# A change to a kernel

A Trainium2 kernel in raw Bass. Each change is traced through the code before it is run; then its result is given, and at the end why.

## The inputs

From the reference program:

~~~python
kernel_name = 'mk_flamingo_gated_d1_seqx_r4_bbd7c3'
~~~

The reference program's inputs, by name, type and shape:

~~~text
x: float32 [8, 256, 256]
ctx_1024: float32 [8, 120, 256]
g_xattn: float32 [1]
g_ffn: float32 [1]
L0_xattn_Wq: float32 [256, 256]
L0_xattn_bq: float32 [256]
L0_xattn_Wk: float32 [256, 256]
L0_xattn_bk: float32 [256]
L0_xattn_Wv: float32 [256, 256]
L0_xattn_bv: float32 [256]
L0_ffn_router_w: float32 [8, 256]
L0_ffn_gate_w: float32 [8, 704, 256]
L0_ffn_up_w: float32 [8, 704, 256]
L0_ffn_down_w: float32 [8, 256, 704]
~~~

## The kernel

This version passes the check below. Parts that the changes do not touch are left out, as marked.

~~~python
from contextlib import ExitStack
import concourse.bass as bass
from concourse import mybir
F32 = mybir.dt.float32
F32R = mybir.dt.float32r
BF16 = mybir.dt.bfloat16
I32 = mybir.dt.int32
U32 = mybir.dt.uint32
ALU = mybir.AluOpType
ACT = mybir.ActivationFunctionType
AX_X = mybir.AxisListType.X
P = 128
B, S, H = 8, 256, 256
K = 120
N = B * S
E, I = 8, 704
C = H // P
TB = S // P
# ... lines 19 to 25 stand in the diff
LAST = I - (CI - 1) * P
HALF = I // 2
GU = C * 2 * I
SIDE = I + LAST
ROW = SIDE + I
SPLIT = 3
THIRD = 4
RAW = 2
G = 336
BL = (G + P - 1) // P
BLOCK = tuple(min(P, G - P * k) for k in range(BL))
SIZES = (2 * P, 2 * P + 16, G)
FULL = BL - 1
MORE = (N - 1) // G
NP = E + MORE
NT = E * BL
NX = MORE * BL
# ... lines 43 to 49 left out
def flamingo_moe(nc, x, ctxT, g_x, g_f, WqT, WkT, Wv, bv, WrT, Wgu, Wd, WdL, out):
    with ExitStack() as stack:
        def sb(name, shape, dt=F32):
            return stack.enter_context(nc.sbuf_tensor(name, shape, dt))
        def sem(name):
            return stack.enter_context(nc.semaphore(name))
        rows = nc.dram_tensor("x1_rows", (N + 1, H), F32, kind="Internal").ap()
        raw_gu = sb("raw_gu", [P, RAW, GU])
        both = sb("both", [P, C * B * K + CI * H])
        ctx_sb = both[:, 0:C * B * K].rearrange("p (c n) -> p c n", c=C)
        raw_d = both[:, C * B * K - CI * H:].rearrange("p (r c n) -> p r c n", r=2, c=CI)
        wgu = sb("wgu", [P, SPLIT * 2 * C * ROW + LAST], F32R)
        wd = sb("wd", [P, SPLIT, CI, 2, H], F32R)
# ... lines 63 to 71 left out
        tri = sb("tri", [P, P], BF16)
        ones_b = sb("ones_b", [P, P], BF16)
        iota_p = sb("iota_p", [P, 1])
        iota_lo = sb("iota_lo", [P, P], BF16)
# ... lines 76 to 81 stand in the diff
        A = sb("A", [P, C, B, K + E])
        V_all = sb("V_all", [P, B * H])
        xin = sb("xin", [P, NTOK, H])
        mv1 = sb("mv1", [P, NTOK, 2])
        rs1 = sb("rs1", [P, NTOK])
        nm1 = sb("nm1", [P, NTOK])
        nwt = sb("nwt", [P, 3, NT])
# ... lines 89 to 93 left out
        cnt = sb("cnt", [P, 4, E])
        over = sb("over", [P, 1])
        slot = sb("slot", [P, NTOK])
        base = sb("base", [P, NTOK])
        slot_i = sb("slot_i", [P, 3, NTOK], I32)
        used = sb("used", [P, 1], I32)
        tokens = sb("tokens", [P, E], I32)
        r3 = sb("r3", [P, NTOK, 3, 2], BF16)
        picked = sb("picked", [P, 2, NT])
        stat = sb("stat", [P, 2, NT])
        table = sb("table", [P, NT], I32)
# ... lines 105 to 107 left out
        with ExitStack() as early:
# ... lines 109 to 116 left out
            x1 = sb_early("x1", [P, 2, TB, H])
# ... lines 118 to 122 left out
        def part(room, start, *dims):
            size = 1
            for d in dims:
                size *= d
            names = " ".join("abc"[:len(dims)])
            view = room[:, start:start + size]
            if len(dims) > 1:
                view = view.rearrange(f"p ({names}) -> p {names}", **dict(zip("abc", dims)))
            return view, start + size
        quiet = x1[:, 0, 0, :].bitcast(BF16)
        free_c = both[:, 0:C * B * K]
        def sorting(columns):
            ohhi, _ = part(free_c[:, 0:NTOK * columns // 2].bitcast(BF16), 0, NTOK, columns)
            at = NTOK * columns // 2
            ohlo, _ = part(free_c[:, at:at + NTOK * P // 2].bitcast(BF16), 0, NTOK, P)
            at += NTOK * P // 2
            uv, _ = part(free_c[:, at:at + NTOK * columns].bitcast(BF16), 0, NTOK, 2 * columns)
            return ohhi, ohlo, uv
        def raw_of(j, c):
            return raw_gu[:, j % RAW, 2 * I * c:2 * I * (c + 1)].rearrange("p (o s n) -> p s o n", o=2, s=2)
        def start_of(j, w_part, c):
            return ((j % SPLIT * 2 + w_part) * C + c) * ROW
        def halves(j, w_part, c):
            start = start_of(j, w_part, c)
            both_sides = wgu[:, start:start + 2 * SIDE].rearrange("p (s i) -> p s i", s=2)
            return both_sides[:, :, 0:I].rearrange("p s (o n) -> p s o n", o=2)
        def tails(j, w_part):
            start = start_of(j, w_part, 0)
            return wgu[:, start:start + C * ROW].rearrange("p (c n) -> p c n", c=C)[:, :, I:SIDE]
        def raw_tails(j):
            return raw_gu[:, j % RAW].rearrange("p (c n) -> p c n", c=C)[:, :, 2 * I - LAST:2 * I]
# ... lines 154 to 156 left out
        ohhi, ohlo, uv = sorting(NT)
        ohhi_x, ohlo_x, uv_x = sorting(NX)
        V, at = part(V_all, 0, SLOTS, W)
        prob, at = part(V_all, at, 2 * TB, KB)
        sr, at = part(V_all, at, NTOK, E)
        vr, at = part(V_all, at, NTOK, E)
        mean_w, at = part(V_all, at, P)
        rsel, _ = part(V_all[:, 0:NTOK * 3 * NT].bitcast(BF16), 0, NTOK, 6 * NT)
        sg, _ = part(V_all, NTOK * 3 * NT, 2, G)
        free_m = MT[:].rearrange("p c n -> p (c n)")
        lg, at = part(free_m, 0, NTOK, E)
        top, at = part(free_m, at, NTOK, E)
# ... lines 169 to 175 stand in the diff
        unread = xn[:, 0]
        sums = sum2[:, 0]
        off = sum2[:, 1]
        free_q = wqT[:].rearrange("p c n -> p (c n)")
        rk, at = part(free_q, 0, NTOK, E)
        rem, at = part(free_q, at, NTOK, 2, 2)
        beyond, at = part(free_q, at, E, MORE)
        xg, at = part(free_x, 0, SEATS * BL, H)
        xh, at = part(free_a, 0, BL, H)
        slot_f, at = part(free_a, at, NTOK)
        slot_h, _ = part(free_a[:, at:at + NTOK // 2].bitcast(BF16), 0, NTOK)
        at += NTOK // 2
        apart, at = part(free_a, at, THIRD, P)
        tabf, at = part(free_a, at, NT)
        tab2, at = part(free_a, at, NT)
        free_r = raw_gu[:, 0, :]
        iota_x, _ = part(free_r[:, 0:NX * NTOK // 2].bitcast(BF16), 0, NTOK, NX)
        at = NX * NTOK // 2
        past, at = part(free_r, at, NTOK, MORE)
        turns, at = part(free_r, at, NTOK)
        own, at = part(free_r, at, NTOK, E)
        place, at = part(free_r, at, NTOK)
        away, at = part(free_r, at, NTOK)
        far, at = part(free_r, at, NTOK)
        far_h, _ = part(free_r[:, at:at + NTOK // 2].bitcast(BF16), 0, NTOK)
        at += NTOK // 2
        rsel_x, _ = part(free_r[:, at:at + NTOK * 3 * NX].bitcast(BF16), 0, NTOK, 6 * NX)
        at += NTOK * 3 * NX
        tabx, at = part(free_r, at, 2, NX)
        iota_k, at = part(free_r, at, MORE, 1)
        done, at = part(free_r, at, MORE, E)
        ends, at = part(free_r, at, 3, E)
        ex_f, at = part(free_r, at, MORE)
        def seat(j, k):
            return xg[0:BLOCK[k], (j % SEATS) * BL + k, :]
        def index(j, k):
            if j < E:
                return table[0:BLOCK[k], BL * j + k:BL * j + k + 1]
            return table_x[0:BLOCK[k], BL * (j - E) + k:BL * (j - E) + k + 1]
        def moment(j, k, n):
            if j < E:
                return stat[0:BLOCK[k], n, BL * j + k:BL * j + k + 1]
            return stat_x[0:BLOCK[k], n, BL * (j - E) + k:BL * (j - E) + k + 1]
        ps = stack.enter_context(nc.psum_tensor("ps", [P, 8, 512], F32))
        d_x = [sem(f"d_x{i}") for i in range(B)]
        d_wv, d_bv, d_wr, d_g = sem("d_wv"), sem("d_bv"), sem("d_wr"), sem("d_g")
        d_ctx = [sem("d_ctx0"), sem("d_ctx1")]
# ... lines 223 to 229 stand in the diff
        t_v, v_v = sem("t_v"), sem("v_v")
        t_a, a_a = sem("t_a"), sem("a_a")
        v_wqx, t_wqbk = sem("v_wqx"), sem("t_wqbk")
        v_chain, v_quiet = sem("v_chain"), sem("v_quiet")
# ... lines 234 to 237 left out
        v_x1, v_aggr, a_sum, a_var = sem("v_x1"), sem("v_aggr"), sem("a_sum"), sem("a_var")
        d_row = [sem("d_row0"), sem("d_row1")]
        d_zrow = sem("d_zrow")
# ... lines 241 to 246 left out
        v_rsel, t_stat, v_stat = sem("v_rsel"), sem("t_stat"), sem("v_stat")
        v_sort = sem("v_sort")
        t_rk, v_lo, t_tab, v_tab = sem("t_rk"), sem("v_lo"), sem("t_tab"), sem("v_tab")
        d_gath = [[sem(f"d_gath{r}_{k}") for k in range(FULL)] for r in range(SEATS)]
# ... lines 251 to 255 left out
        t_gu, a_sg, v_h = sem("t_gu"), sem("a_sg"), sem("v_h")
        a_hT, v_hT = sem("a_hT"), sem("v_hT")
        t_y, v_out, t_y3, v_out3 = sem("t_y"), sem("v_out"), sem("t_y3"), sem("v_out3")
        v_used, v_over, p_more, v_more, t_more, v_where = sem("v_used"), sem("v_over"), sem("p_more"), sem("v_more"), sem("t_more"), sem("v_where")
# ... lines 260 to 270 stand in the diff
            else:
                eng.wait_ge(p_ld, j + 1 if j < SPLIT else j - (E - SPLIT) + 1)
        def load_of(j):
            return (j, 1) if j < E else (E + (j - E) % RAW, (j - E) // RAW + 1)
# ... lines 275 to 284 left out
        def count(eng, j):
            return eng.value_load(tokens[0:1, j:j + 1], min_val=0, max_val=N) if j < E else None
# ... lines 287 to 300 left out
        def third(eng, name, n_tokens, run, left_out=None):
# ... lines 302 to 324 left out
        def guess(eng, chain, var, t):
            ve, y = nwt[:, 0, t], nwt[:, 1, t]
            chain(eng.tensor_scalar(ve, var, EPS, None, ALU.add))
            return eng.tensor_scalar(y.bitcast(I32), ve.bitcast(I32), -0.5, float(MAGIC), ALU.mult, ALU.add)
# ... lines 329 to 337 left out
        def newton_fused(eng, chain, mean, rs, nm, t):
            ve, y, a = nwt[:, 0, t], nwt[:, 1, t], nwt[:, 2, t]
            for step in range(3):
                chain(eng.tensor_tensor(a, y, y, ALU.mult))
                chain(eng.scalar_tensor_tensor(out=a, in0=a, scalar=-0.5, in1=ve, op0=ALU.mult, op1=ALU.mult))
                chain(eng.scalar_tensor_tensor(out=rs if step == 2 else y, in0=a, scalar=1.5, in1=y, op0=ALU.add, op1=ALU.mult))
            return eng.scalar_tensor_tensor(out=nm, in0=mean, scalar=-1.0, in1=rs, op0=ALU.mult, op1=ALU.mult)
        ALL = slice(0, NTOK)
        OWN = 3
        FIRST, HERE = slice(0, 2 * TB), slice(2 * TB, TB * (OWN + 1))
        AWAY = slice(TB * (OWN + 1), NTOK)
# ... lines 349 to 353 left out
        def _(sp):
            def ap(t, c):
                return t.rearrange("(c p) n -> p c n", c=c)
            for c in range(C):
                sp.dma_start(wkT[:, c, :], WkT[P * c:P * c + P, :]).then_inc(d_wq[c], 16)
            xv = x.rearrange("b (t p) h -> b p t h", p=P)
            sp.dma_start(xin[:, 0:TB, :], xv[0]).then_inc(d_x[0], 16)
            sp.dma_start(wv[:, :, 0:H], ap(Wv, C)).then_inc(d_wv, 16)
            for b in range(2, B):
                sp.dma_start(xin[:, TB * b:TB * b + TB, :], xv[b]).then_inc(d_x[b], 16)
                if b == 2:
                    sp.dma_start(wrT[:], ap(WrT, C)).then_inc(d_wr, 16)
                    sp.dma_start(wrl[:], WrT[H - 1:H, :].to_broadcast([P, E])).then_inc(d_wr, 16)
            def load_gu(j, of):
# ... lines 368 to 374 stand in the diff
            def load_d(j, of, tail):
                if j == SPLIT:
                    sp.wait_ge(a_xhT, 1)
                elif j:
                    before = j if j < SPLIT else j - 1
                    if before > HAND_D:
                        sp.wait_ge(a_hd, before - HAND_D)
                    low_d_done(sp, before - 1)
                place = raw_d[:, room_d(j)]
                sp.dma_start(place[:, 0:CI - 1].rearrange("p c n -> p (c n)"), of).then_inc(d_d[load_of(j)[0]], 16)
                for start in (0, LAST):
                    sp.dma_start(place[start:start + LAST, CI - 1, :], tail).then_inc(d_d[load_of(j)[0]], 16)
            load_d(0, Wd[0], WdL[0])
            load_gu(0, Wgu[0])
# ... lines 389 to 394 stand in the diff
                load_gu(e, Wgu[e])
                load_d(e, Wd[e], WdL[e])
            sp.wait_ge(v_used, 1)
            sizes = [count(sp, j) for j in range(E)]
            def run(j):
                if j == E:
                    sp.wait_ge(v_where, 2)
                sp.wait_ge(a_hg, j - RAW + 1 - HAND_GU)
                e = sp.value_load(expert_x[0:1, j - E:j - E + 1], min_val=0, max_val=E - 1)
# ... lines 404 to 406 left out
            surplus(sp, "sp", run)
            def sent(r):
                def both_of(first):
                    third(sp, "sp", sizes[r + SEATS], lambda: sp.wait_ge(d_scat[r], 16 * (first + BL)),
                          lambda: sp.wait_ge(d_scat[r], 16 * (first + FULL)))
                if r + SEATS < E:
                    third(sp, "sp", sizes[r], lambda: both_of(BL), lambda: both_of(FULL))
                else:
                    third(sp, "sp", sizes[r], lambda: sp.wait_ge(d_scat[r], 16 * BL),
                          lambda: sp.wait_ge(d_scat[r], 16 * FULL))
# ... lines 417 to 419 left out
        def _(pool):
# ... lines 421 to 427 left out
            for make in kinds:
                make().then_inc(k_pool, 1)
            fl = dict(allow_small_or_imprecise_dtypes=True)
            pool.wait_ge(k_pool, 5)
            pool.affine_select(out=ident[:], in_=ident[:], compare_op=ALU.not_equal, fill=1.0, base=0,
                               pattern=[[-1, P]], channel_multiplier=1).then_inc(k_pool, 1)
            pool.affine_select(out=tri[:], in_=tri[:], compare_op=ALU.is_gt, fill=0.0, base=0,
                               pattern=[[1, P]], channel_multiplier=-1).then_inc(k_pool, 1)
            pool.iota(iota_p[:], pattern=[[0, 1]], base=0, channel_multiplier=1, **fl).then_inc(k_pool, 1)
# ... lines 437 to 442 stand in the diff
                    pool.wait_ge(a_hg, j + 1 - HAND_GU)
                raw, hi, lo = raw_of(j, c), halves(j, 0, c), halves(j, 1, c)
                for n in range(pieces):
                    where = (slice(None), n // 2, n % 2) if pieces > 1 else slice(None)
                    pool.tensor_tensor(lo[where], raw[where], hi[where].bitcast(F32), ALU.subtract)
                if c == C - 1:
                    pool.tensor_tensor(tails(j, 1), raw_tails(j), tails(j, 0).bitcast(F32), ALU.subtract).then_inc(p_lg, 1)
            def low_gu(j, pieces):
                for c in range(C):
                    low_gu_chunk(j, c, pieces)
            def low_d(j, pieces):
                if j >= HAND_D:
                    pool.wait_ge(a_hd, j + 1 - HAND_D)
                raw = raw_d[:, room_d(j)]
                for c in range(0, CI, CI // pieces):
                    some = slice(c, c + CI // pieces)
                    ins = pool.tensor_tensor(wd[:, j % SPLIT, some, 1, :], raw[:, some, :],
                                             wd[:, j % SPLIT, some, 0, :].bitcast(F32), ALU.subtract)
                ins.then_inc(p_ld, 1)
            linked = [0]
            def link(ins):
                linked[0] += 1
                ins.then_inc(p_chain, 1)
                pool.wait_ge(p_chain, linked[0])
# ... lines 467 to 469 left out
            pool.tensor_scalar(V[96:P], bvb[96:P].unsqueeze(1).to_broadcast([P - 96, SLOTS, W]), tgn[96:P, 0:1], None,
                               ALU.mult).then_inc(p_vb, 1)
# ... lines 472 to 474 left out
            def own_d(e):
                pool.wait_ge(d_d[e], 48)
                link(pool.tensor_copy(wd[:, e % SPLIT, :, 0, :], raw_d[:, room_d(e)]))
                low_d(e, 3)
            def own_gu(e):
                pool.wait_ge(d_gu[e], 16)
                for c in range(C):
                    pool.tensor_copy(halves(e, 0, c), raw_of(e, c))
                link(pool.tensor_copy(tails(e, 0), raw_tails(e)))
                low_gu(e, 4)
# ... lines 485 to 492 stand in the diff
            link(pool.tensor_tensor(rem[:, :, 0], mv2[:], r3[:, :, 0], ALU.subtract))
            link(pool.tensor_copy(r3[:, :, 1], rem[:, :, 0]))
            link(pool.tensor_tensor(rem[:, :, 1], rem[:, :, 0], r3[:, :, 1], ALU.subtract))
            pool.tensor_copy(r3[:, :, 2], rem[:, :, 1]).then_inc(p_r3, 1)
            for par in range(2):
                pool.wait_ge(d_row[par], 16 * (B // 2))
            pool.wait_ge(d_zrow, 16)
            pool.wait_ge(v_tab, 1)
            def fetch(j, k, signal):
                pool.indirect_dma_start(
                    out=seat(j, k), out_offset=None, in_=rows,
                    in_offset=bass.IndirectOffsetOnAxis(ap=index(j, k), axis=0)).then_inc(signal, 16)
            def send(j, k, signal):
# ... lines 506 to 509 left out
                pool.indirect_dma_start(
                    out=out, out_offset=bass.IndirectOffsetOnAxis(ap=index(j, k), axis=0),
                    in_=seat(j, k), in_offset=None, bounds_check=N - 1,
                    oob_is_err=False).then_inc(signal, 16)
            def sent(r):
                def both_of(first):
                    third(pool, "pool", sizes[r + SEATS], lambda: pool.wait_ge(d_scat[r], 16 * (first + BL)),
                          lambda: pool.wait_ge(d_scat[r], 16 * (first + FULL)))
                if r + SEATS < E:
                    third(pool, "pool", sizes[r], lambda: both_of(BL), lambda: both_of(FULL))
                else:
                    third(pool, "pool", sizes[r], lambda: pool.wait_ge(d_scat[r], 16 * BL),
                          lambda: pool.wait_ge(d_scat[r], 16 * FULL))
            def gather_full(j):
                r = j % SEATS
                if j >= SEATS:
                    third(pool, "pool", sizes[j - SEATS], lambda: pool.wait_ge(d_scat[r], 16 * BL),
# ... lines 527 to 529 left out
            def gather_rest(j):
                if j == 0:
                    pool.wait_ge(v_used, 1)
                sizes.append(count(pool, j))
                third(pool, "pool", sizes[j], lambda: fetch(j, FULL, d_rest[j % SEATS]))
            def scatter_full(j):
                for k in range(FULL):
                    send(j, k, d_scat[j % SEATS])
            def scatter_rest(j):
                third(pool, "pool", sizes[j], lambda: send(j, FULL, d_scat[j % SEATS]))
            sizes = []
# ... lines 541 to 546 stand in the diff
            low_d(SPLIT - 1, 1)
            gather_rest(AHEAD)
            for j in range(1, E - AHEAD):
                gather_full(j + AHEAD)
# ... lines 551 to 553 left out
                gather_rest(j + AHEAD)
                scatter_rest(j - 1)
            for j in range(E - AHEAD - 1, E):
                scatter_full(j)
# ... lines 558 to 564 stand in the diff
                    for r in range(SEATS):
                        sent(r)
                if j >= E + SEATS:
                    pool.wait_ge(d_more_out, 16 * BL * (j - SEATS - E + 1))
                for k in range(BL):
                    fetch(j, k, d_more_in)
                low_gu(j, 1)
                low_d(j, 1)
                for k in range(BL):
# ... lines 574 to 576 left out
        def _(act):
            rv = rows[0:N].rearrange("(b t p) h -> b p t h", p=P, t=TB)
# ... lines 579 to 586 left out
            act.dma_start(bvb[:, 0:H], bv.to_broadcast([P, H])).then_inc(d_bv, 16)
# ... lines 588 to 594 left out
            def norm1(i):
# ... lines 596 to 601 left out
                for k in range(TB):
                    t = TB * i + k
                    ins = act.activation(xn[:, i % 2, k, 0:H - 1], xin[:, t, 0:H - 1], ACT.Identity,
                                         scale=rs1[:, t:t + 1], bias=nm1[:, t:t + 1])
                ins.then_inc(a_xn, 1)
            def scored(q):
                n, m = q // 2, q % 2
                act.wait_ge(t_a, q + 1)
# ... lines 610 to 616 left out
            def exps(i):
                act.wait_ge(v_max, i + 1)
                if i >= 2:
                    act.wait_ge(t_t2, i - 1)
                    act.wait_ge(v_x1, i - 1)
                for k in range(TB):
                    t, at = TB * i + k, TB * (i % 2) + k
                    ins = act.activation(prob[:, at, 0:K], scores_of(i)[:, k, 0:K], ACT.Exp, scale=-1.0,
                                         bias=negmax[:, t:t + 1], accum_out=prob[:, at, K:KB])
                ins.then_inc(a_exp, 1)
            def turned2(i):
# ... lines 628 to 630 left out
                act.activation(pT[:], ps[0:KB, 3, 0:S], ACT.Copy).then_inc(a_pT, 1)
# ... lines 632 to 639 left out
            def high_gu(j, part, parts):
                c = part * C // parts
                some = slice(None) if parts == C else slice(part % 2, part % 2 + 1)
                high(raw_of(j, c)[:, some], halves(j, 0, c)[:, some])
                if part == parts - 1:
                    high(raw_tails(j), tails(j, 0)).then_inc(a_hg, 1)
            def high_d(j, part, parts):
                size = CI // parts
                some = slice(size * part, size * (part + 1))
# ... lines 649 to 651 left out
            def statistics(i):
                n, t = 3 * (i - B + 2), slice(TB * i, TB * i + TB)
                act.wait_ge(v_x1, i + 1)
                if n:
                    act.wait_ge(a_var, 1)
                for k in range(TB):
                    ins = act.activation(unread[:, k, :], x1[:, i % 2, k, :], ACT.Identity, accum_out=sums[:, k:k + 1])
                ins.then_inc(a_sum, 1)
# ... lines 660 to 663 left out
                for k in range(TB):
                    ins = act.activation(unread[:, k, :], x1[:, i % 2, k, :], ACT.Square, bias=off[:, k:k + 1], accum_out=sums[:, k:k + 1])
                ins.then_inc(a_sum, 1)
# ... lines 667 to 683 left out
            act.activation(tg[:], ps[:, 7, 0:2], ACT.Tanh, scale=float(H)).then_inc(a_tg, 1)
# ... lines 685 to 696 left out
            for i in range(B):
                turned2(i)
                if i:
                    act.wait_ge(v_x1, i)
                    act.dma_start(rv[i - 1], x1[:, (i - 1) % 2]).then_inc(d_row[(i - 1) % 2], 16)
                if i + 3 < B:
                    norm1(i + 3)
                if i + 1 < B:
                    exps(i + 1)
# ... lines 706 to 714 stand in the diff
                act.activation(apart[:, t, :], iota_lo[:], ACT.Abs, scale=-1.0, bias=slot_f[:, t:t + 1]).then_inc(a_off, 1)
            for t in range(THIRD):
                act.wait_ge(a_off, t + 1)
                ins = act.activation(ohlo[:, t, :], apart[:, t, :], ACT.Relu, scale=-1.0, bias=1.0)
            ins.then_inc(a_lo, 1)
            split_first_gu(1)
            act.wait_ge(d_d[SPLIT - 1], 48)
            high_d(SPLIT - 1, 0, 1)
            split_first_gu(SPLIT - 1)
            def gathered(j, k):
# ... lines 725 to 728 left out
                if j >= E:
                    act.wait_ge(d_more_in, 16 * BL * (j - E + 1))
# ... lines 731 to 734 left out
                else:
                    third(act, "act", sizes[j - SEATS], lambda: act.wait_ge(d_rest[j % SEATS], 32),
# ... lines 737 to 768 left out
            def split_gu(j):
                act.wait_ge(d_gu[load_of(j)[0]], 16 * load_of(j)[1])
                act.wait_ge(t_gu, 2 * CI * (j - SPLIT + 1))
                for n in range(4):
                    high_gu(j, n, 4)
            def split_d(j, n):
                if n == 0:
                    act.wait_ge(d_d[load_of(j)[0]], 48 * load_of(j)[1])
                    act.wait_ge(t_y, FULL * (j - SPLIT + 1))
                    act.wait_ge(t_y3, j - SPLIT + 1)
# ... lines 779 to 785 left out
            act.wait_ge(v_used, 1)
            sizes = [count(act, 0)]
            act.wait_ge(v_stat, 1)
# ... lines 789 to 818 left out
            def run(j):
# ... lines 820 to 831 left out
                act.wait_ge(d_more_out, 16 * BL * (j - E + 1))
            surplus(act, "act", run)
        @block.tensor
        def _(pe):
# ... lines 836 to 845 left out
            def score_weights(q):
# ... lines 847 to 853 left out
                last.then_inc(t_a, 1)
            def router_mean():
                pe.wait_ge(d_wr, 32)
                pe.wait_ge(k_pool, 5)
# ... lines 858 to 861 left out
            def turn_wv():
                pe.wait_ge(d_wv, 16)
                pe.wait_ge(k_pool, 6)
# ... lines 865 to 947 left out
            def spread_gates():
                pe.wait_ge(d_g, 32)
                pe.wait_ge(k_pool, 5)
                pe.matmul(ps[:, 7, 0:2], mean_w[0:1, :], gates[0:1, :], start=True, stop=True).then_inc(t_tg, 1)
            query_bias()
            for _ in range(5):
                pe.matmul(ps[:, 7, 0:2 * H], quiet[:, 0:P], quiet[:], start=True, stop=True)
            turn_wv()
# ... lines 956 to 962 stand in the diff
            pe.wait_ge(a_a, 2)
            scores(0)
            turn_bv()
# ... lines 966 to 972 left out
            for i in range(B):
                turn2(i)
                if i + 1 < B:
                    scores(i + 1)
                if i + 2 < B:
                    turn1(i + 2)
                values(i)
                if i + 1 < B:
                    context(i + 1)
# ... lines 982 to 988 stand in the diff
            for t in range(NTOK):
                last = pe.matmul(ps[:, 0, E * (t + 1):E * (NTOK + 1)].rearrange("p (t e) -> p t e", e=E), ones_b[:],
# ... lines 991 to 1013 stand in the diff
                for k in range(FULL):
                    pe.wait_ge(a_xh, FULL * j + k + 1)
                    for c in range(C):
# ... lines 1017 to 1053 left out
            def down(j, n_tokens):
# ... lines 1055 to 1058 left out
                def add(k, s):
                    i = ORDER[s]
                    some = slice(P * k, P * k + BLOCK[k])
                    pairs = [(2 * i, 0), (2 * i, 1), (2 * i + 1, 0)] if i < CI - 1 else [(2 * i, 0), (2 * i, 1)]
                    for n, (h_part, w_part) in enumerate(pairs):
                        last = pe.matmul(y_of(j, k), hT[:, h_part, some], wd[:, j % SPLIT, i, w_part, :],
# ... lines 1065 to 1067 left out
                for k in range(FULL):
                    for s in range(CI - 1):
                        if k == 0:
                            pe.wait_ge(v_hT, CI * j + s + 1)
                        add(k, s)
                    if j == E - 1:
                        pe.wait_ge(v_hT, CI * j + CI)
                        add(k, CI - 1).then_inc(t_y, 1)
                if j != E - 1:
                    pe.wait_ge(v_hT, CI * j + CI)
                    for k in range(FULL):
                        add(k, CI - 1).then_inc(t_y, 1)
                def last_block():
                    if j + 1 < E:
                        pe.wait_ge(v_xhT3, j + 2)
                    for s in range(CI):
                        last = add(FULL, s)
# ... lines 1085 to 1092 stand in the diff
                sizes.append(count(pe, j + 2))
                if j + 1 < E:
                    turn_x(j + 1, sizes[j + 1])
                down(j, sizes[j])
            def run(j):
                if j == E:
# ... lines 1099 to 1101 left out
                                         start=(t == 0), stop=(t == NTOK - 1))
                    for t in range(NTOK):
                        last = pe.matmul(ps[:, 3, 0:6 * NX], ohlo_x[:, t, :], rsel_x[:, t, :],
                                         start=(t == 0), stop=(t == NTOK - 1))
# ... lines 1106 to 1112 stand in the diff
                down(j, None)
            surplus(pe, "pe", run)
        @block.vector
        def _(dve):
            chained = [0]
            def link(ins):
                chained[0] += 1
                ins.then_inc(v_chain, 1)
                dve.wait_ge(v_chain, chained[0])
            def measured(lo, hi):
                for b in range(lo, hi):
                    dve.wait_ge(d_x[b], 16)
                    for k in range(TB):
                        ins = dve.bn_stats(st1[:, TB * b + k, :], xin[:, TB * b + k, :])
                return ins
            def moments(t):
                for n in range(t.start, t.stop):
                    ins = dve.bn_aggr(mv1[:, n, :], st1[:, n, :])
                return ins
            def scales(t, chain):
                link(guess(dve, link, mv1[:, t, 1], t))
                newton_fused(dve, chain, mv1[:, t, 0], rs1[:, t], nm1[:, t], t).then_inc(v_st1, 1)
# ... lines 1135 to 1137 left out
            dve.tensor_tensor(wqx[:, :, 0:H - 1], wqT[:, :, 0:H - 1], wqT[:, :, H - 1:H].to_broadcast([P, C, H - 1]),
                              ALU.subtract).then_inc(v_wqx, 1)
# ... lines 1140 to 1143 left out
            def context(i):
                dve.wait_ge(t_v, i + 1)
                dve.tensor_scalar(V[0:K, i % SLOTS, :], ps[0:K, 6, 0:W], tgn[0:K, 0:1], None, ALU.mult).then_inc(v_v, 1)
            def minima(i):
                dve.wait_ge(t_s, i + 1)
                dve.tensor_copy(sr[:, TB * i:TB * i + TB, :], scores_of(i)[:, :, K:K + E])
                dve.tensor_reduce(negmax[:, TB * i:TB * i + TB], scores_of(i)[:, :, 0:K], AX_X, ALU.min).then_inc(v_max, 1)
# ... lines 1151 to 1154 left out
            def residual(i):
                dve.wait_ge(t_pv, i + 1)
                if i >= 2:
                    dve.wait_ge(d_row[i % 2], 16 * (i // 2))
                for k in range(TB):
                    t = TB * i + k
                    ins = dve.scalar_tensor_tensor(out=x1[:, i % 2, k, :], in0=ps[:, 4 + k, 0:H],
                                                   scalar=rsum[:, t:t + 1], in1=xin[:, t, :],
                                                   op0=ALU.mult, op1=ALU.add)
                ins.then_inc(v_x1, 1)
            def statistics(i, k):
                dve.bn_stats(st2[:, TB * i + k, :], x1[:, i % 2, k, :]).then_inc(v_chain, 1)
                chained[0] += 1
            def moments2(i):
                dve.wait_ge(v_chain, chained[0])
                for k in range(TB):
                    ins = dve.bn_aggr(mv2[:, TB * i + k, :], st2[:, TB * i + k, :])
                ins.then_inc(v_aggr, 1)
            def router_part(i):
                dve.tensor_copy(vr[:, TB * i:TB * i + TB, :], ps[:, 4:4 + TB, H:W]).then_inc(v_vr, 1)
            def logits(t, values):
                dims = [P, t.stop - t.start, E]
# ... lines 1177 to 1179 left out
            def link_across(ins):
                chained[0] += 1
                ins.then_inc(v_chain, 1)
# ... lines 1183 to 1190 left out
                dve.wait_ge(v_chain, chained[0])
# ... lines 1192 to 1194 left out
            dims = [P, C, B, E]
            dve.tensor_tensor(A[:, :, :, K:K + E], wrT[:].unsqueeze(2).to_broadcast(dims),
                              wrl[:].unsqueeze(1).unsqueeze(1).to_broadcast(dims), ALU.subtract).then_inc(v_ax, 1)
# ... lines 1198 to 1200 left out
            for c in range(C):
                ins = dve.tensor_tensor(wrc[:, c, :], wrT[:, c, :], ps[:, 6, 8:8 + E], ALU.subtract)
            ins.then_inc(v_wrc, 1)
            scales(HERE, link_across)
            dve.wait_ge(v_st1, 2)
            link(moments(AWAY))
            guess(dve, link, mv1[:, AWAY, 1], AWAY).then_inc(v_guess1, 1)
# ... lines 1208 to 1214 stand in the diff
                residual(i)
                router_part(i)
                context(i + 1)
                if i < B - 2:
                    dve.wait_ge(v_x1, i + 1)
# ... lines 1220 to 1223 left out
            sums(B - 1)
            link(dve.tensor_tensor(scale[:], rsum[:], rs1[:], ALU.mult))
            dve.wait_ge(v_max, B)
            dve.wait_ge(v_vr, B - 1)
            EARLY, LATE = slice(0, NTOK - TB), slice(NTOK - TB, NTOK)
            logits(EARLY, vr[:, EARLY])
            dve.wait_ge(t_pv, B)
            logits(LATE, ps[:, 4:4 + TB, H:W])
            dims = [P, NTOK, E]
            link(dve.tensor_reduce(best[:], lg[:], AX_X, ALU.max))
            link(dve.tensor_tensor(top[:], lg[:], best[:].unsqueeze(2).to_broadcast(dims), ALU.is_equal))
            link(dve.tensor_tensor(top[:], top[:], iota_w[:].to_broadcast(dims), ALU.mult))
            link(dve.tensor_reduce(first[:], top[:], AX_X, ALU.max))
            dve.tensor_tensor(oh[:, 0:NTOK, :], iota_w[:].to_broadcast(dims), first[:].unsqueeze(2).to_broadcast(dims),
                              ALU.is_equal).then_inc(v_sort, 1)
            dve.tensor_scalar(base[:], first[:], -float(N), float(E * N), ALU.mult, ALU.add)
            residual(B - 1)
            dve.wait_ge(v_sort, 1)
            dve.wait_ge(t_rk, 1)
            link(dve.tensor_tensor(rk[:], ps[:, 0, 0:NTOK * E].rearrange("p (t e) -> p t e", e=E), oh[:, 0:NTOK, :], ALU.mult))
            link(dve.tensor_reduce(slot[:], rk[:], AX_X, ALU.add))
            link(dve.tensor_tensor(slot_i[:, 0, :], slot[:], base[:], ALU.add))
            dve.tensor_scalar(slot_i[:, 1, :], slot_i[:, 0, :], P - 1, None, ALU.bitwise_and)
            link(dve.tensor_scalar(slot_i[:, 2, :], slot_i[:, 0, :], 7, None, ALU.logical_shift_right))
            dve.tensor_copy(slot_f[:], slot_i[:, 1, :]).then_inc(v_slot, 1)
            dve.tensor_copy(slot_h[:], slot_i[:, 2, :]).then_inc(v_slot, 1)
            dve.wait_ge(v_slot, 1)
# ... lines 1251 to 1289 stand in the diff
                                  ALU.subtract).then_inc(v_xhT, 1)
            def turned_x3(j, n_tokens):
                def low():
                    dve.wait_ge(a_xhT3, j + 1)
                    dve.tensor_tensor(xhT[:, j % 2, 1, :, REST], TURNED3, xhT[:, j % 2, 0, :, REST].bitcast(F32),
                                      ALU.subtract).then_inc(v_xhT3, 1)
                third(dve, "dve", n_tokens, low, lambda: dve.sem_inc(v_xhT3, 1))
            def gated(q):
# ... lines 1298 to 1300 left out
                if chunk(q) < CI - 1:
                    dve.tensor_tensor(up, sg[:, q % 2, :], up, ALU.mult).then_inc(v_h, 1)
                else:
                    dve.tensor_tensor(up[0:LAST], sg[LAST:P, q % 2, :], up[LAST:P], ALU.mult).then_inc(v_h, 1)
            def low_h(q):
# ... lines 1306 to 1308 left out
                if i < CI - 1:
                    dve.tensor_tensor(hT[:, 2 * i + 1, :], h, hT[:, 2 * i, :].bitcast(F32), ALU.subtract).then_inc(v_hT, 1)
                else:
                    dve.tensor_tensor(hT[LAST:P, PARTS - 1, :], h[0:LAST], hT[0:LAST, PARTS - 1, :].bitcast(F32),
                                      ALU.subtract).then_inc(v_hT, 1)
            def finish(j, n_tokens):
                def add(k):
# ... lines 1316 to 1320 left out
                    return dve.scalar_tensor_tensor(out=seat(j, k), in0=y_of(j, k), scalar=tg[0:size, 1:2], in1=seat(j, k),
                                                    op0=ALU.mult, op1=ALU.add)
                for k in range(FULL):
                    add(k).then_inc(v_out, 1)
                third(dve, "dve", n_tokens, lambda: add(FULL).then_inc(v_out3, 1), lambda: dve.sem_inc(v_out3, 1))
            def low_d(j):
                dve.wait_ge(a_hd, j + 1 - HAND_D)
                raw = raw_d[:, room_d(j)]
                for c in range(0, CI, CI // 2):
                    some = slice(c, c + CI // 2)
                    ins = dve.tensor_tensor(wd[:, j % SPLIT, some, 1, :], raw[:, some, :],
                                            wd[:, j % SPLIT, some, 0, :].bitcast(F32), ALU.subtract)
                ins.then_inc(v_ld, 1)
            def experts(j, n_tokens, n_next):
# ... lines 1335 to 1343 left out
                if j and SPLIT <= j + AHEAD < E:
                    low_d(j + AHEAD)
                finish(j, n_tokens)
# ... lines 1347 to 1364 stand in the diff
            def where():
                dve.wait_ge(p_more, 1)
                dve.wait_ge(p_ld, SPLIT)
                dve.wait_ge(v_ld, E - SPLIT)
                dve.wait_ge(a_hd, E - HAND_D)
                link(dve.tensor_tensor(past[:], slot[:].unsqueeze(2).to_broadcast([P, NTOK, MORE]), bounds[:].to_broadcast([P, NTOK, MORE]), ALU.is_ge))
                link(dve.tensor_reduce(turns[:], past[:], AX_X, ALU.add))
                link(dve.memset(ends[:, 1, :], 0.0))
                link(dve.tensor_tensor_scan(ends[:, 0, :], cnt[:, 1, :], ends[:, 1, :], 0.0, ALU.add, ALU.add))
                link(dve.tensor_tensor(ends[:, 2, :], ends[:, 0, :], cnt[:, 1, :], ALU.subtract))
                link(dve.tensor_tensor(own[:], oh[:, 0:NTOK, :], ends[:, 2:3, :].to_broadcast([P, NTOK, E]), ALU.mult))
                link(dve.tensor_reduce(place[:], own[:], AX_X, ALU.add))
                link(dve.tensor_tensor(place[:], place[:], turns[:], ALU.add))
                link(dve.tensor_scalar(place[:], place[:], -1.0, float(N), ALU.add, ALU.mult))
                link(dve.tensor_scalar(away[:], turns[:], -float(G), None, ALU.mult))
                link(dve.tensor_tensor(place[:], place[:], away[:], ALU.add))
                link(dve.tensor_tensor(place[:], place[:], slot[:], ALU.add))
                link(dve.tensor_scalar(away[:], turns[:], 0.5, float(1 << 20), ALU.is_lt, ALU.mult))
                link(dve.tensor_tensor(slot_i[:, 0, :], place[:], away[:], ALU.add))
# ... lines 1384 to 1389 left out
                dims = [P, NTOK, NX]
# ... lines 1391 to 1393 left out
                spread_rows(ohhi_x, rsel_x, 0, NTOK, NX).then_inc(v_more, 1)
# ... lines 1395 to 1402 left out
                roots(stat_x, NX).then_inc(v_where, 1)
# ... lines 1404 to 1439 left out
~~~

## The check

Each version is built for the chip and then run in the instruction-level simulator with its race detector on. The run must end, and the outputs must be finite and agree with the reference within bounds. A version can fail by a data race, a semaphore race, a deadlock, NaN or inf, wrong values, a read of memory that it has not written, or a refusal by the build. The simulator fills memory that was never written with NaN and refuses most reads of bytes that still belong to an earlier tile.

## Change 1, to the kernel above

~~~diff
--- before.py
+++ after.py
@@ -19,7 +19,7 @@
 KB = K + 1
 W = H + E
 SLOTS = 4
-FIRST_ROWS = 12
+ROWS = (6, 12)
 HAND_GU, HAND_D = 1, 2
 NTOK = N // P
 CI = (I + P - 1) // P
@@ -76,6 +76,7 @@
         iota_t = sb("iota_t", [P, NTOK, 1], BF16)
         iota_w = sb("iota_w", [P, 1, E])
         bounds = sb("bounds", [P, 1, MORE])
+        iota_hi = sb("iota_hi", [P, 1, NT], BF16)
         MT = sb("MT", [P, C, H])
         negc = sb("negc", [P, C])
         wqbk = sb("wqbk", [P, C])
@@ -169,7 +170,6 @@
         scale, at = part(free_m, at, NTOK)
         best, at = part(free_m, at, NTOK)
         first, at = part(free_m, at, NTOK)
-        iota_hi, _ = part(free_m[:, at:at + NT * NTOK // 2].bitcast(BF16), 0, NTOK, NT)
         early_w = raw_gu[:, 1, :]
         wkT, at = part(early_w, 0, C, H + 1)
         wvT, at = part(early_w, at, C, H + P)
@@ -223,7 +223,7 @@
         d_wq = [sem(f"d_wq{c}") for c in range(C)]
         d_gu, d_d = [sem(f"d_gu{j}") for j in range(E + RAW)], [sem(f"d_d{j}") for j in range(E + RAW)]
         a_hg, a_hd = sem("a_hg"), sem("a_hd")
-        p_lg, v_lg, p_ld, v_ld = sem("p_lg"), sem("v_lg"), sem("p_ld"), sem("v_ld")
+        p_lg, p_ld, v_ld = sem("p_lg"), sem("p_ld"), sem("v_ld")
         k_pool = sem("k_pool")
         a_tg, t_tg = sem("a_tg"), sem("t_tg")
         t_mt, a_neg, a_mt, a_wqbk = sem("t_mt"), sem("a_neg"), sem("a_mt"), sem("a_wqbk")
@@ -260,11 +260,6 @@
         idle = sem("idle")
         def room_d(j):
             return 1 if j < SPLIT else (j + 1) % 2
-        def low_gu_done(eng, j):
-            if j == 1:
-                eng.wait_ge(v_lg, 1)
-            else:
-                eng.wait_ge(p_lg, j if j else 1)
         def low_d_done(eng, j):
             if SPLIT <= j < E:
                 eng.wait_ge(v_ld, j - SPLIT + 1)
@@ -368,7 +363,7 @@
                 if j >= RAW:
                     if j - RAW >= HAND_GU:
                         sp.wait_ge(a_hg, j - RAW + 1 - HAND_GU)
-                    low_gu_done(sp, j - RAW)
+                    sp.wait_ge(p_lg, j - RAW + 1)
                 elif j == 1:
                     sp.wait_ge(t_u, 2)
                 sp.dma_start(raw_gu[:, j % RAW], of).then_inc(d_gu[load_of(j)[0]], 16)
@@ -389,6 +384,10 @@
             load_gu(1, Wgu[1])
             for e in range(1, SPLIT):
                 load_d(e, Wd[e], WdL[e])
+                if e == SPLIT - 1:
+                    sp.wait_ge(v_x1, B)
+                    sp.dma_start(rows[N - S:N].rearrange("(t p) h -> p t h", p=P), x1[:, (B - 1) % 2]).then_inc(d_row[(B - 1) % 2], 16)
+                    sp.dma_start(rows[N:N + 1, :], x1[0:1, (B - 1) % 2, 0, :]).then_inc(d_zrow, 16)
                 load_gu(e + 1, Wgu[e + 1])
             load_d(SPLIT, Wd[SPLIT], WdL[SPLIT])
             for e in range(SPLIT + 1, E):
@@ -437,6 +436,7 @@
             pool.iota(iota_lo[:], pattern=[[1, P]], base=0, channel_multiplier=0, **fl).then_inc(k_pool, 1)
             pool.iota(iota_w[:].rearrange("p a b -> p (a b)"), pattern=[[-1, E]], base=E, channel_multiplier=0, **fl).then_inc(k_pool, 1)
             pool.iota(iota_t[:].rearrange("p a b -> p (a b)"), pattern=[[1, NTOK]], base=-NTOK, channel_multiplier=0, **fl).then_inc(k_pool, 1)
+            pool.iota(iota_hi[:].rearrange("p a (e k) -> p (a e) k", e=E), pattern=[[NTOK, E], [1, BL]], base=0, channel_multiplier=0, **fl).then_inc(k_pool, 1)
             pool.iota(bounds[:].rearrange("p a b -> p (a b)"), pattern=[[G, MORE]], base=G, channel_multiplier=0, **fl).then_inc(k_pool, 1)
             def low_gu_chunk(j, c, pieces):
                 if j >= HAND_GU:
@@ -485,8 +485,6 @@
             own_d(0)
             own_gu(0)
             own_d(1)
-            pool.wait_ge(t_a, 4)
-            pool.iota(iota_hi.rearrange("p t (e k) -> p t e k", e=E), pattern=[[0, NTOK], [NTOK, E], [1, BL]], base=0, channel_multiplier=0, **fl).then_inc(k_pool, 1)
             pool.wait_ge(v_aggr, B - 2)
             pool.wait_ge(a_var, 2)
             link(pool.tensor_copy(r3[:, :, 0], mv2[:]))
@@ -541,6 +539,7 @@
             for j in range(AHEAD):
                 gather_full(j)
                 gather_rest(j)
+            low_gu(1, 1)
             low_gu_chunk(SPLIT - 1, 0, 1)
             low_gu_chunk(SPLIT - 1, 1, 1)
             gather_full(AHEAD)
@@ -558,7 +557,7 @@
                 scatter_rest(j)
             def run(j):
                 if j == E:
-                    pool.wait_ge(p_lg, E - 1)
+                    pool.wait_ge(p_lg, E)
                     pool.iota(iota_x[:].rearrange("p t (e k) -> p t e k", e=MORE), pattern=[[0, NTOK], [NTOK, MORE], [1, BL]], base=0, channel_multiplier=0, **fl)
                     pool.iota(iota_k[:].rearrange("p a b -> p (a b)"), pattern=[[1, MORE]], base=0, channel_multiplier=0, **fl).then_inc(p_more, 1)
                     pool.wait_ge(v_where, 1)
@@ -706,9 +705,6 @@
                 if i + 2 < B:
                     turned1(i + 2)
             statistics(B - 2)
-            act.wait_ge(v_x1, B)
-            act.dma_start(rv[B - 1], x1[:, (B - 1) % 2]).then_inc(d_row[(B - 1) % 2], 16)
-            act.dma_start(rows[N:N + 1, :], x1[0:1, (B - 1) % 2, 0, :]).then_inc(d_zrow, 16)
             statistics(B - 1)
             act.wait_ge(v_slot, 1)
             for t in range(THIRD):
@@ -956,7 +952,7 @@
             score_weights(0)
             score_weights(1)
             router_mean()
-            pe.wait_ge(k_pool, 12)
+            pe.wait_ge(k_pool, 13)
             pe.wait_ge(a_a, 1)
             turn1(0)
             spread_gates()
@@ -982,7 +978,7 @@
             def spin(n):
                 for _ in range(n):
                     pe.matmul(ps[:, 1, 0:P], ones_b[:], tri[:], start=True, stop=True)
-            spin(54)
+            spin(36)
             pe.wait_ge(v_sort, 1)
             pe.matmul(ps[:, 0, 0:(NTOK + 1) * E], tri[:], oh[:].rearrange("p t e -> p (t e)"), start=True, stop=False,
                       skip_group_check=True)
@@ -991,23 +987,23 @@
                                  oh[:, t:t + 1, :].to_broadcast([P, NTOK - t, E]), start=False, stop=(t == NTOK - 1),
                                  skip_group_check=True)
             last.then_inc(t_rk, 1)
-            spin(104)
+            spin(80)
             pe.wait_ge(v_lo, 1)
             pe.wait_ge(a_lo, 1)
             for t in range(NTOK):
                 last = pe.matmul(ps[:, 2, 0:2 * NT], ohlo[:, t, :], uv[:, t, :],
                                  start=(t == 0), stop=(t == NTOK - 1))
             last.then_inc(t_tab, 1)
-            pe.wait_ge(v_used, 1)
-            sizes = [count(pe, 0), count(pe, 1)]
             pe.wait_ge(v_rsel, 1)
             for t in range(NTOK):
-                if t == FIRST_ROWS:
-                    pe.wait_ge(v_rsel, 2)
+                if t in ROWS:
+                    pe.wait_ge(v_rsel, 2 + ROWS.index(t))
                 last = pe.matmul(ps[:, 3, 0:6 * NT], ohlo[:, t, :], rsel[:, t, :],
                                  start=(t == 0), stop=(t == NTOK - 1))
             last.then_inc(t_stat, 1)
-            spin(50)
+            spin(56)
+            pe.wait_ge(v_used, 1)
+            sizes = [count(pe, 0), count(pe, 1)]
             def turn_x(j, n_tokens):
                 if j:
                     pe.wait_ge(v_xhT, j)
@@ -1085,8 +1081,9 @@
                     last.then_inc(t_y3, 1)
                 third(pe, "pe", n_tokens, last_block, lambda: pe.sem_inc(t_y3, 1))
             turn_x(0, sizes[0])
+            spin(16)
             for j in range(E):
-                low_gu_done(pe, j)
+                pe.wait_ge(p_lg, j + 1)
                 pe.wait_ge(v_xhT, j + 1)
                 for s in range(CI):
                     sized(pe, "pe", sizes[j], lambda n: up(j, s, n))
@@ -1106,7 +1103,7 @@
                     last.then_inc(t_more, 1)
                     pe.wait_ge(v_where, 2)
                 turn_x(j, None)
-                low_gu_done(pe, j)
+                pe.wait_ge(p_lg, j + 1)
                 pe.wait_ge(v_xhT, j + 1)
                 for s in range(CI):
                     up(j, s, G)
@@ -1208,7 +1205,7 @@
             dve.wait_ge(a_tg, 2)
             dve.wait_ge(p_vb, 1)
             context(0)
-            dve.wait_ge(k_pool, 12)
+            dve.wait_ge(k_pool, 13)
             minima(1)
             for i in range(B - 1):
                 sums(i)
@@ -1251,39 +1248,41 @@
             for t in range(THIRD, NTOK):
                 dve.tensor_scalar(ohlo[:, t, :], iota_lo[:], slot_f[:, t:t + 1], None, ALU.is_equal)
             dve.wait_ge(v_slot, 2)
-            dve.wait_ge(k_pool, 13)
             dims = [P, NTOK, NT]
-            link(dve.tensor_tensor(ohhi[:], iota_hi, slot_h[:].unsqueeze(2).to_broadcast(dims), ALU.is_equal))
+            link(dve.tensor_tensor(ohhi[:], iota_hi[:].to_broadcast(dims), slot_h[:].unsqueeze(2).to_broadcast(dims), ALU.is_equal))
             dve.tensor_tensor(uv[:, :, 0:NT], ohhi[:], iota_t[:].to_broadcast(dims), ALU.mult)
             dve.tensor_scalar(uv[:, :, NT:2 * NT], ohhi[:], iota_p[:, 0:1], None, ALU.mult).then_inc(v_lo, 1)
-            dve.tensor_copy(tokens[:], ps[:, 0, NTOK * E:(NTOK + 1) * E]).then_inc(v_used, 1)
-            dve.tensor_copy(cnt[:, 0, :], ps[:, 0, NTOK * E:(NTOK + 1) * E])
             def spread_rows(mask, out, lo, hi, n):
                 dims = [P, hi - lo, 6, n]
                 return dve.tensor_tensor(out[:, lo:hi].rearrange("p t (a n) -> p t a n", a=6), mask[:, lo:hi].unsqueeze(2).to_broadcast(dims),
                                          r3[:].rearrange("p t a b -> p t (a b)")[:, lo:hi].unsqueeze(3).to_broadcast(dims), ALU.mult)
             dve.wait_ge(p_r3, 1)
-            spread_rows(ohhi, rsel, 0, FIRST_ROWS, NT).then_inc(v_rsel, 1)
+            spread_rows(ohhi, rsel, 0, ROWS[0], NT).then_inc(v_rsel, 1)
             dve.wait_ge(t_tab, 1)
-            link(dve.tensor_scalar(tabf[:], ps[:, 2, 0:NT], float(P), float(N), ALU.mult, ALU.add))
-            link(dve.tensor_tensor(tab2[:], tabf[:], ps[:, 2, NT:2 * NT], ALU.add))
+            dve.tensor_scalar(tabf[:], ps[:, 2, 0:NT], float(P), float(N), ALU.mult, ALU.add).then_inc(v_chain, 1)
+            chained[0] += 1
+            dve.tensor_copy(cnt[:, 0, :], ps[:, 0, NTOK * E:(NTOK + 1) * E])
+            dve.wait_ge(v_chain, chained[0])
+            dve.tensor_tensor(tab2[:], tabf[:], ps[:, 2, NT:2 * NT], ALU.add).then_inc(v_chain, 1)
+            chained[0] += 1
+            dve.tensor_copy(tokens[:], ps[:, 0, NTOK * E:(NTOK + 1) * E]).then_inc(v_used, 1)
+            dve.wait_ge(v_chain, chained[0])
             dve.tensor_copy(table[:], tab2[:]).then_inc(v_tab, 1)
-            spread_rows(ohhi, rsel, FIRST_ROWS, NTOK, NT).then_inc(v_rsel, 1)
+            spread_rows(ohhi, rsel, ROWS[0], ROWS[1], NT).then_inc(v_rsel, 1)
+            spread_rows(ohhi, rsel, ROWS[1], NTOK, NT).then_inc(v_rsel, 1)
+            dve.wait_ge(t_stat, 1)
+            def roots(out, n):
+                flat = picked[:, :, 0:n]
+                parts = ps[:, 3, 0:6 * n].rearrange("p (s a n) -> p s a n", s=3, a=2)
+                link(dve.tensor_reduce(flat, parts.rearrange("p s a n -> p a n s"), AX_X, ALU.add))
+                some = slice(0, n)
+                link(guess(dve, link, picked[:, 1, some], some))
+                return newton_fused(dve, link, picked[:, 0, some], out[:, 0, :], out[:, 1, :], some)
+            roots(stat, NT).then_inc(v_stat, 1)
             link(dve.tensor_tensor(beyond[:], cnt[:, 0, :].unsqueeze(2).to_broadcast([P, E, MORE]), bounds[:].to_broadcast([P, E, MORE]), ALU.is_gt))
             link(dve.tensor_reduce(cnt[:, 1, :], beyond[:], AX_X, ALU.add))
             link(dve.tensor_reduce(over[:], cnt[:, 1, :], AX_X, ALU.add))
             dve.tensor_copy(used[:], over[:]).then_inc(v_over, 1)
-            dve.wait_ge(t_stat, 1)
-            def roots(out, n):
-                flat = picked[:, :, 0:n]
-                parts = ps[:, 3, 0:6 * n].rearrange("p (s a n) -> p s a n", s=3, a=2)
-                link(dve.tensor_copy(flat, parts[:, 2]))
-                link(dve.tensor_tensor(flat, parts[:, 1], flat, ALU.add))
-                link(dve.tensor_tensor(flat, parts[:, 0], flat, ALU.add))
-                some = slice(0, n)
-                link(guess(dve, link, picked[:, 1, some], some))
-                return newton_fused(dve, link, picked[:, 0, some], out[:, 0, :], out[:, 1, :], some)
-            roots(stat, NT).then_inc(v_stat, 1)
             def turned_x(j):
                 dve.wait_ge(a_xhT, j + 1)
                 dve.tensor_tensor(xhT[:, j % 2, 1, :, 0:FULL * P], TURNED, xhT[:, j % 2, 0, :, 0:FULL * P].bitcast(F32),
@@ -1347,18 +1346,9 @@
             for par in range(2):
                 dve.wait_ge(d_row[par], 16 * (B // 2))
             dve.wait_ge(d_zrow, 16)
-            def low_gu(j, c):
-                raw, hi, lo = raw_of(j, c), halves(j, 0, c), halves(j, 1, c)
-                ins = dve.tensor_tensor(lo, raw, hi.bitcast(F32), ALU.subtract)
-                if c == C - 1:
-                    ins = dve.tensor_tensor(tails(j, 1), raw_tails(j), tails(j, 0).bitcast(F32), ALU.subtract)
-                    ins.then_inc(v_lg, 1)
             sizes = [count(dve, 0), count(dve, 1)]
-            dve.wait_ge(a_hg, 1)
-            low_gu(1, 0)
             turned_x(0)
             turned_x3(0, sizes[0])
-            low_gu(1, 1)
             for j in range(E):
                 experts(j, sizes[j], sizes[j + 1])
                 sizes.append(count(dve, j + 2))
~~~

### Trace

1. The diff in order.
- `FIRST_ROWS` becomes `ROWS = (6, 12)`.
- `iota_hi` becomes its own BF16 tensor `[P, 1, NT]` instead of a view in `free_m`.
- `v_lg` and `low_gu_done` go, and all users wait on `p_lg`.
- SP takes over the last row DMA and the zero-row DMA from ACT.
- The Pool iota of `iota_hi` moves early and loses `wait_ge(t_a, 4)`. The `k_pool` waits move from 12 to 13.
- Pool takes `low_gu(1, 1)` from DVE. Pool's `run` waits for `p_lg` E.
- On PE, `v_used` and the counts move behind the statistics matmuls. Spins change length, and `spin(16)` is new after `turn_x(0)`.
- On DVE, the `tokens`/`cnt` copies move, `rsel` comes in three pieces, `roots` uses one `tensor_reduce`, and the `over` chain follows `roots`.

2. Constants: NTOK=16, MORE=2047//336=6, BL=3, FULL=2, NT=24, NX=18, CI=6, LAST=64, SIDE=768, ROW=1472.

3. `iota_hi`: the view "p a (e k) -> p (a e) k" is [P, 8, 3], and the pattern `[[16, 8], [1, 3]]` gives 16e+k, at most 114, exact in bf16. Broadcasting over 16 tokens gives what the old `[0, NTOK]` pattern wrote. The tensor costs 48 bytes per partition; the total cannot be formed here.

4. Does `k_pool` still count right? `kinds` gives 5, ident 6, tri 7, `iota_p` 8, `iota_lo` 9, `iota_w` 10, `iota_t` 11, `iota_hi` 12, `bounds` 13. The old total at that point was 12, so 13 covers all. DVE waits 13 before `minima(1)`, long before it reads `iota_hi` or `bounds`. The removed `dve.wait_ge(k_pool, 13)` is thus replaced.

5. Did the removed `pool.wait_ge(t_a, 4)` guard anything else? Pool next writes `r3` (own tensor) and `rem`, which lies in `free_q`, the bytes of `wqT`. It first waits `v_aggr` B-2=6. That follows `residual(5)`, which waits `t_pv` 6. PE must have run the score weights before the scores of those batches, and TensorE matmuls complete in program order by the Trainium skill's TensorE page. DVE's own read of `wqT` for `wqx` is earlier on DVE. The exact place of `score_weights(2)` and `(3)` is left out, but batch 5 cannot be scored without its part of `A`.

6. The row DMA on SP. `rows[N - S:N]` with (t p) is batch 7, the same as `rv[B-1]`. ACT sends batches 0 to 6 in its loop. `d_row[1]` gets 16 each from batches 1, 3, 5 and then 7. `residual(7)` waits for 48, and SP issues batch 7 only after `v_x1` reaches 8, so the 48 cannot be met by the wrong DMA. Final waits are 64. `d_zrow` still reaches 16.

7. Can SP block? Before the new wait it does `load_gu(1)` (`t_u` 2), `load_d(1)` (`p_ld` 1), `load_gu(2)` (`p_lg` 1), `load_d(2)` (`p_ld` 2). Pool supplies the `p_ld` and `p_lg` counts by `own_d(0)`, `own_gu(0)`, `own_d(1)`, all before its wait on `d_row`. ACT's needs, `d_gu[1]`, `d_d[2]`, `d_gu[2]`, are issued before SP waits on `v_x1`. DVE's residuals need no later load. No cycle forms here.

8. Who may reuse the `x1` bytes now that ACT no longer issues the DMA? The DMA only reads `x1`. Pool waits `d_row` and `d_zrow` before any gather; DVE waits on both before `turned_x(0)`. ACT's expert work waits for gathers. ACT's visible earlier writes go to `wgu` and `wd`. ACT's `act.wait_ge(v_x1, B)` is repeated inside `statistics(B - 1)` as `v_x1` i+1.

9. `p_lg` order: `own_gu(0)` 1, `low_gu(1, 1)` 2, the two chunks for expert 2 give 3, later ones follow in order. Thus PE's `p_lg` j+1 names expert j. `load_gu(3)` waits `a_hg` 1 and `p_lg` 2, so both readers of raw slot 1 are done. `low_gu(1)` waits `a_hg` 1, from `split_first_gu(1)`. At the end Pool's iota into `raw_gu[:, 0]` waits `p_lg` 8, matching one more increment. Operands are SBUF only, legal for GpSimd.

10. Does `low_gu(1, 1)` after the first gathers create a cycle? The gathers for j<AHEAD have no scatter before them on Pool, need `v_used` and `v_tab`, and neither depends on `p_lg` 2. ACT's `split_first_gu(1)` waits for data loaded before SP's `load_gu(3)`. PE reaches expert 1 after expert 0, which needs only `p_lg` 1. It closes.

11. DVE and PE around `v_used`. DVE: `v_lo`, rsel rows 0:6 (`v_rsel` 1), wait `t_tab`, `tabf`, `cnt` copy, `tab2`, `tokens` with `v_used`, `table` with `v_tab`, then `v_rsel` 2 and 3. PE: tab matmuls need `v_lo` only; statistics wait `v_rsel` 1 at t=0, 2 at t=6, 3 at t=12; then `v_used`. No cycle.

12. Is bank 0 still safe for the later copies? Between `t_rk` and `v_used` PE writes banks 1 (spin), 2 and 3. Both copies now end by `v_used`, where formerly the `cnt` copy came after it. `tab2` reads bank 2 while PE may write bank 3 or wait: different banks.

13. Same-engine reads: `tabf` to `tab2` waits `chained`, `tab2` to `table` likewise. `cnt[:, 0]` carries no increment, but the later linked instructions on the FIFO engine complete after it, before `beyond` reads it.

14. `roots`: [P, 3, 2, n] viewed as [P, 2, n, 3] and reduced over the innermost gives [P, 2, n], the shape of `flat`. It has one PSUM input, fp32, and VectorE may read it. The summation order changes by rounding only. With n=18 it fits `picked`. PE's next write of bank 3 is behind `a_xh`, and ACT waits `v_stat` first. The `over` chain afterwards reads SBUF only, and `v_over` still comes.

15. `spin(16)` after `turn_x(0)` writes `ps[:, 1, 0:P]` with nothing waited. Would it hit what `turn_x(0)` just wrote, which ACT and DVE read as `TURNED` or `TURNED3`? Those definitions are left out. If either lay in bank 1, this would be a bank conflict and a clobber. The printed lines do not show that, and `ones_b` and `tri` are permanent tensors. It stays open as residual risk.

16. Weighing: counters, row order, bank use and views agree in every printed line. The riskiest new access is the SP read of `x1` and write of `rows`, closed by `sp.wait_ge(v_x1, B)` and the `d_row`/`d_zrow` waits on Pool and DVE. One unseen point is the bank of `TURNED` against `spin(16)`, where a fault would be a data race. The forecast is a pass.

Verdict before the run: it passes the check (chance of passing: 80 in 100).

### Result

The version passed the check.

## Why change 1 passed

A near version failed with a data race:

~~~text
RaceCondition: Single-core race (core 0)
READ(cnt) without proper synchronization with prior op WRITE(cnt) which is DVE instruction #182, but this READ is only synchronized with DVE instructions through #181.
Prior Instruction I-7615 : DVE TensorCopy out=[dt.float32@cnt_set:[[32, 128], [1, 8]]] in=[dt.float32@ps_set+128:[[4096, 128], [1, 8]]] 
Current Instruction I-7620 : DVE TensorTensor out=[dt.float32@wqT_set+192:[[514, 128], [1, 48]]] in=[dt.float32@cnt_set:[[32, 128], [1, 8], [0, 6]], dt.float32@bounds_set:[[6, 128], [0, 8], [1, 6]]] op=AluOpType.is_gt  update:S[v_chain]++1
~~~

From that version to this one:

~~~diff
--- before.py
+++ after.py
@@ -1262,17 +1262,13 @@
             dve.tensor_scalar(tabf[:], ps[:, 2, 0:NT], float(P), float(N), ALU.mult, ALU.add).then_inc(v_chain, 1)
             chained[0] += 1
-            dve.tensor_copy(tokens[:], ps[:, 0, NTOK * E:(NTOK + 1) * E]).then_inc(v_used, 1)
+            dve.tensor_copy(cnt[:, 0, :], ps[:, 0, NTOK * E:(NTOK + 1) * E])
             dve.wait_ge(v_chain, chained[0])
             dve.tensor_tensor(tab2[:], tabf[:], ps[:, 2, NT:2 * NT], ALU.add).then_inc(v_chain, 1)
             chained[0] += 1
-            dve.tensor_copy(cnt[:, 0, :], ps[:, 0, NTOK * E:(NTOK + 1) * E])
+            dve.tensor_copy(tokens[:], ps[:, 0, NTOK * E:(NTOK + 1) * E]).then_inc(v_used, 1)
             dve.wait_ge(v_chain, chained[0])
             dve.tensor_copy(table[:], tab2[:]).then_inc(v_tab, 1)
             spread_rows(ohhi, rsel, ROWS[0], ROWS[1], NT).then_inc(v_rsel, 1)
             spread_rows(ohhi, rsel, ROWS[1], NTOK, NT).then_inc(v_rsel, 1)
-            link(dve.tensor_tensor(beyond[:], cnt[:, 0, :].unsqueeze(2).to_broadcast([P, E, MORE]), bounds[:].to_broadcast([P, E, MORE]), ALU.is_gt))
-            link(dve.tensor_reduce(cnt[:, 1, :], beyond[:], AX_X, ALU.add))
-            link(dve.tensor_reduce(over[:], cnt[:, 1, :], AX_X, ALU.add))
-            dve.tensor_copy(used[:], over[:]).then_inc(v_over, 1)
             dve.wait_ge(t_stat, 1)
             def roots(out, n):
@@ -1284,4 +1280,8 @@
                 return newton_fused(dve, link, picked[:, 0, some], out[:, 0, :], out[:, 1, :], some)
             roots(stat, NT).then_inc(v_stat, 1)
+            link(dve.tensor_tensor(beyond[:], cnt[:, 0, :].unsqueeze(2).to_broadcast([P, E, MORE]), bounds[:].to_broadcast([P, E, MORE]), ALU.is_gt))
+            link(dve.tensor_reduce(cnt[:, 1, :], beyond[:], AX_X, ALU.add))
+            link(dve.tensor_reduce(over[:], cnt[:, 1, :], AX_X, ALU.add))
+            dve.tensor_copy(used[:], over[:]).then_inc(v_over, 1)
             def turned_x(j):
                 dve.wait_ge(a_xhT, j + 1)
~~~

The weak point is `cnt[:, 0, :]`. Its `dve.tensor_copy` has no increment, and `beyond` reads it on the same engine. The rule, from the message and from the Trainium skill's VectorE page, is that a same-engine read-after-write on VectorE, with no explicit drain between, needs a waited completion.

In the near version the copy stood after `tab2`'s increment. The following `dve.wait_ge(v_chain, chained[0])` therefore proved completion only through `tab2`. `table` and the two `spread_rows` raise `v_tab` and `v_rsel`, which DVE does not wait on before `beyond`. The message agrees: the write of `cnt` is DVE instruction #182, and the read in I-7620 is synchronized only through #181, which by code order is `tab2`.

Here the copy stands before `tab2`, so the wait on `tab2`'s increment before `table` covers it. Moving `beyond` behind `roots(stat, NT)` adds a second cover, since the links there wait on still later DVE increments. Either move alone should satisfy the rule (not run). In the kernel before the change, the copy was followed by two linked instructions, `tabf` and `tab2`, ahead of `beyond`.

On a chip the near version was not run. The skill measured stale reads between consecutive DVE instructions and found that one intervening DVE instruction removed them. Three stand between here, so the checker is stricter than that measurement.

The trace in hindsight. The forecast was right. Step 13 decided it: it noticed that the `cnt` copy "carries no increment" and closed this with later linked instructions, which is the real protection, though step 16 ranked the SP read of `x1` as riskier.

Step 8 is false: "ACT's visible earlier writes go to `wgu` and `wd`". After the removed DMAs, ACT also writes `unread`, `apart` and `ohlo`. Step 11 is false where it says that the tab matmuls "need `v_lo` only": PE also executes `pe.wait_ge(a_lo, 1)` before them, because ACT writes the first `THIRD` tiles of `ohlo`. The printed ACT code raises `a_lo` after waits on `v_x1` and `v_slot`, which DVE raises before `v_lo`, so those waits add no cycle.

Step 5 rests on unseen calls of `moments2` and `score_weights`, step 14 on unseen ACT and PE lines, and step 15 on the unseen `TURNED` and `TURNED3`. The pass settles, for the checker only, that `spin(16)` in bank 1 conflicts with nothing.

To carry over. When same-engine Vector instructions are reordered around a chained semaphore, check for each one without an increment that Vector waits on the increment of a later Vector compute instruction (not of a `sem_inc`), or has an explicit drain, before its result is read.
